# A change to a kernel

A Trainium2 kernel in raw Bass. Each change is traced through the code before it is run; then its result is given, and at the end why.

## The inputs

From the reference program:

~~~python
kernel_name = 'mk_gnn_ffn_d1_gnn_r8_cb85c2'
~~~

The reference program's inputs, by name, type and shape:

~~~text
x: float32 [384, 1024]
src: int32 [6144]
dst: int32 [6144]
edge_type_5: int32 [6144]
L0_gnn_edge_type_weights: float32 [4]
L0_gnn_wq: float32 [1024, 1024]
L0_gnn_bq: float32 [1024]
L0_gnn_wk: float32 [1024, 1024]
L0_gnn_bk: float32 [1024]
L0_gnn_wv: float32 [1024, 1024]
L0_gnn_bv: float32 [1024]
L0_gnn_wiq: float32 [1024, 1024]
L0_gnn_biq: float32 [1024]
L0_gnn_wik: float32 [1024, 1024]
L0_gnn_bik: float32 [1024]
L0_gnn_wiv: float32 [1024, 1024]
L0_gnn_biv: float32 [1024]
L0_gnn_wo: float32 [1024, 1024]
L0_gnn_bo: float32 [1024]
L0_ffn_q_w: float32 [1024, 1024]
L0_ffn_k_w: float32 [1024, 1024]
L0_ffn_v_w: float32 [64, 1024, 128]
L0_ffn_o_w: float32 [64, 128, 1024]
L0_ffn_sel_v_w: float32 [64, 1024]
L0_ffn_sel_o_w: float32 [64, 1024]
L0_ffn_route_scale: float32 [1]
~~~

## The kernel

This version passes the check below. Parts that the changes do not touch are left out, as marked.

~~~python
import concourse.bass as bass
from concourse import mybir
from contextlib import ExitStack
P = 128
N = 384
NT = N // P
D = 1024
KT = D // P
HALF = D // 2
EDGES = 6144
CHUNKS = EDGES // P
GD = 64
PAIRS = D // P
FH = 8
FE = 8
# ... lines 16 to 20 left out
RING = 3
U_PAIR = 3 * PAIRS
U_WO = U_PAIR + 3 * PAIRS
U_ROUTER = U_WO + 8
U_HEAD = U_ROUTER + 1
# ... lines 26 to 50 left out
PLACE = {name: U_HEAD + n for n, name in enumerate(laid_out())}
UNITS = U_HEAD + len(PLACE)
R = {name: U_HEAD + n for n, name in enumerate(ring_order())}
assert U_ROUTER % RING == 2
# ... lines 55 to 60 left out
YF = ((3, 4), (5, 6))
OF_LAST = ((5, 6, 7), (0, 1, 2))
STAGES = 9
SOLO = 3
PIECE = CHUNKS // PAIRS
REPEATED = 2.0 ** 20
# ... lines 67 to 73 stand in the diff
    return 0 if h else 1
def act_rows(n):
    return n // SLOTS * (SLOTS + SOLO) + n % SLOTS + min(n % SLOTS, SOLO)
def dve_rows(n):
    return n // SLOTS * (SLOTS - SOLO) + max(n % SLOTS - SOLO, 0)
def landed(h, b):
# ... lines 80 to 82 left out
class Tally:
# ... lines 84 to 90 left out
    def enter(self, turn, per_turn):
        self.start, self.per_turn = self.n, per_turn
        self.turns = turn * per_turn
# ... lines 94 to 96 left out
def gnn_switch_kernel(nc, x_in, units, biases, bo, edge_type_weights, route_scale, edge_cols, src_row, dst_row, out):
# ... lines 98 to 101 left out
    with ctx:
# ... lines 103 to 107 left out
        w_hi = sb("w_hi", [P, RING, D], f32r)
        w_lo = sb("w_lo", [P, RING, D], f32r)
        hT_hi, hT_lo = sb("hT_hi", [P, KT, N], f32r), sb("hT_lo", [P, KT, N], f32r)
        large = sb("large", [P, 6 * KT * N], f32r)
        qT_hi, qT_lo, kT_hi, kT_lo, vT_hi, vT_lo = (
            large[:, a * KT * N:(a + 1) * KT * N].rearrange("p (k n) -> p k n", k=KT) for a in range(6))
# ... lines 114 to 131 left out
        chosen = spare[:, 544:640].bitcast(bf16).rearrange("p (t g) -> p t g", t=NT)
# ... lines 133 to 155 left out
        bias = sb("bias", [P, 6, KT], fp32)
# ... lines 157 to 182 left out
        ahead = diagonal[:].bitcast(bf16)[:, 0:P]
        ones = diagonal[:].bitcast(bf16)[:, P:2 * P]
# ... lines 185 to 193 left out
        bank = [ctx.enter_context(nc.psum_tensor(f"bank{i}", [P, 512], fp32)) for i in range(8)]
# ... lines 195 to 199 left out
        hi_ready, unit_used = sem("hi_ready"), sem("unit_used")
# ... lines 201 to 207 left out
        tile_done, act_warm, last_normed = sem("tile_done"), sem("act_warm"), sem("last_normed")
# ... lines 209 to 227 left out
        chosen_ready, ranks_done, ranks_copied = sem("chosen_ready"), sem("ranks_done"), sem("ranks_copied")
# ... lines 229 to 236 left out
        fq_hi_done, fq_lo_done, fk_hi_done, fk_lo_done = (sem("fq_hi_done"), sem("fq_lo_done"), sem("fk_hi_done"),
                                                          sem("fk_lo_done"))
        v_gated, fv_hi_done, fv_lo_done = sem("v_gated"), sem("fv_hi_done"), sem("fv_lo_done")
        f_scores, f_max, f_exp, f_norm = sem("f_scores"), sem("f_max"), sem("f_exp"), sem("f_norm")
        f_probs_T, f_pT_hi, f_pT_lo = sem("f_probs_T"), sem("f_pT_hi"), sem("f_pT_lo")
        f_context, context_ready = sem("f_context"), sem("context_ready")
# ... lines 243 to 266 left out
        def _(sp):
# ... lines 268 to 271 left out
            for f in range(2):
                cols = slice(f * HALF, (f + 1) * HALF)
# ... lines 274 to 283 left out
            for t, others in enumerate((slice(1, 3), slice(0, 3, 2), slice(0, 2))):
                sp.dma_start(mask_blocks[:, t, others, :],
                             no_edge.unsqueeze(1).to_broadcast([P, 2, P])).then_inc(no_edge_landed, 16)
            with sp.Fori(1, U_PAIR // RING) as turn:
                for s in range(RING):
                    sp.wait_ge(lo_ready[s], turn)
                    sp.dma_start(w_raw[:, s, :], units[turn * RING + s]).then_inc(raw_landed[s], 16)
            with sp.Fori(U_PAIR // RING, U_PAIR // RING + 4) as turn:
                for s in range(RING):
                    sp.wait_ge(lo_ready[s], turn)
                    sp.dma_start(w_raw[:, s, :], units[turn * RING + s]).then_inc(raw_landed[s], 16)
            sp.wait_ge(zeros_ready, 1)
            sp.dma_start(sums_dram[N:2 * N, :].rearrange("(p r) d -> p (r d)", p=P).rearrange("p (c d) -> p c d", d=P),
                         zeros[:].unsqueeze(1).to_broadcast([P, 3 * KT, P])).then_inc(zeros_landed, 16)
            sp.dma_start(slots_dram.rearrange("(a p) d -> p a d", p=P),
                         zeros[:].unsqueeze(1).to_broadcast([P, SLOTS, P])).then_inc(zeros_landed, 16)
            with sp.Fori(U_PAIR // RING + 4, U_HEAD // RING) as turn:
                for s in range(RING):
                    sp.wait_ge(lo_ready[s], turn)
                    sp.dma_start(w_raw[:, s, :], units[turn * RING + s]).then_inc(raw_landed[s], 16)
# ... lines 304 to 321 left out
            def load_slots(h):
                sp.wait_ge(gated_rows_landed, 16 * 6 * (h + 1))
                if h:
                    for b in (1, 2):
                        sp.wait_ge(y_landed[b], landed(h, b))
                sp.dma_start(slots, slots_dram.rearrange("(a p) d -> p a d", p=P)).then_inc(slots_landed, 16)
# ... lines 328 to 337 left out
            for h in range(1, FH):
                for i in range(1, 4):
                    load_unit("v", h, i)
                load_out(h - 1, 0)
                load_unit("v", h, 4)
                load_out(h - 1, 1)
                load_out(h - 1, 2)
                load_unit("v", h, 5)
                load_unit("v", h, 6)
# ... lines 347 to 354 stand in the diff
                load_unit(*(("k", h + 1) if h < FH - 1 else ("d", 1)))
                load_unit(*(("v", h + 1, 0) if h < FH - 1 else ("d", 2)))
            for i in range(3, 8):
                load_unit("d", i)
            for f in range(2):
                for t in range(NT):
                    sp.wait_ge(out_added, 2 * NT + NT * f + t + 1)
                    sp.dma_start(out_tiles[:, t, f * HALF:(f + 1) * HALF],
                                 x[:, t, f * HALF:(f + 1) * HALF]).then_inc(out_stored, 16)
            sp.wait_ge(out_stored, 16 * 2 * NT)
        @block.gpsimd
        def _(pool):
            pool.memset(minus_half[:], -0.5).then_inc(pool_consts, 1)
            pool.memset(ident[:], 0.0).then_inc(pool_step, 1)
# ... lines 369 to 376 stand in the diff
                                       ALU.pow).then_inc(pool_step, 1)
                    pool.wait_ge(pool_step, 3 + turn + n)
                    pool.tensor_tensor(shift[:, t:t + 1], neg_mean[:, t:t + 1], rstd[:, t:t + 1],
                                       ALU.mult).then_inc(rstd_ready, 1)
            def make_lo(u, s):
                pool.wait_ge(hi_ready, u + 1)
                pool.tensor_tensor(w_lo[:, s, :], w_raw[:, s, :], w_hi[:, s, :].bitcast(fp32),
                                   ALU.subtract).then_inc(lo_ready[s], 1)
# ... lines 385 to 390 left out
            pool.wait_ge(pool_step, 3)
            pool.affine_select(out=diagonal[:], in_=no_edge, compare_op=ALU.not_equal, fill=0.0,
                               base=0, pattern=[[-1, P]], channel_multiplier=1).then_inc(pool_consts, 1)
            pool.affine_select(out=later, in_=later, compare_op=ALU.is_gt, fill=0.0, base=0,
                               pattern=[[1, PIECE * P]], channel_multiplier=-1).then_inc(pool_consts, 1)
# ... lines 396 to 402 stand in the diff
            pool.memset(v2_hi[:].bitcast(fp32), 0.0).then_inc(v2_cleared, 1)
            pool.memset(v2_lo[:].bitcast(fp32), 0.0).then_inc(v2_cleared, 1)
            pool.memset(zeros[:], 0.0).then_inc(zeros_ready, 1)
            pool.wait_ge(weights_ready, 1)
            pool.wait_ge(no_edge_landed, 16 * 2 * NT)
            for j in range(PAIRS):
# ... lines 409 to 413 left out
                make_lo(3 * j + 6, 0)
            make_lo(U_PAIR + 4, 1)
            make_lo(U_PAIR + 5, 2)
            pool.memset(ahead, 1.0).then_inc(pool_step, 1)
            pool.memset(ones, 1.0).then_inc(ffn_consts, 1)
            pool.iota(count_i[:], pattern=[[1, P]], base=0, channel_multiplier=0).then_inc(ffn_consts, 1)
            pool.iota(row_i[:], pattern=[[1, 1]], base=0, channel_multiplier=1).then_inc(ffn_consts, 1)
            for c in range(6):
                pool.memset(block_of[:, c:c + 1], float(c - 8)).then_inc(ffn_consts, 1)
# ... lines 423 to 432 stand in the diff
                pool.wait_ge(hi_ready, r + 1)
                pool.tensor_tensor(w_lo[:, s, :], w_raw[:, s, :], w_hi[:, s, :].bitcast(fp32),
                                   ALU.subtract).then_inc(lo_ready[s], 1)
            def scatter_rows(h, k, t):
                if k == 0 and t == 0:
                    pool.wait_ge(gated_rows_ready, 6 * (h + 1))
# ... lines 439 to 462 left out
            lo_of("q", 0)
            lo_of("k", 0)
            for i in range(8):
                lo_of("v", 0, i)
            lo_of("q", 1)
            lo_of("k", 1)
            lo_of("v", 1, 0)
            lo_of("v", 1, 1)
            for h in range(1, FH):
                if h == 1:
                    lo_of("v", 1, 2)
                    lo_of("v", 1, 3)
                for t in range(NT):
                    scatter_rows(h - 1, 0, t)
# ... lines 477 to 483 stand in the diff
                for i in range(5 if h == 1 else 4, 8):
                    lo_of("v", h, i)
                if h < FH - 1:
                    lo_of("q", h + 1)
                    lo_of("k", h + 1)
                else:
                    lo_of("d", 0)
                    lo_of("d", 1)
                for i in range(SLOTS):
                    add_rows(h - 1, i)
            for i in range(3, 8):
                lo_of("d", i)
        @block.scalar
        def _(act):
# ... lines 498 to 500 left out
            for dst, src in ((etw[:], edge_type_weights.partition_broadcast(P)), (bias[:], biases),
                             (rs[:], route_scale.partition_broadcast(P))):
                act.dma_start(dst, src).then_inc(consts_landed, 16)
            def hi_at(base, step, per):
                first, turn = base
                u = first + step
                s = u % RING
                landed = 16 * (u // RING + 1)
                act.wait_ge(raw_landed[s], turn * (16 * per // RING) + landed)
                act.wait_ge(unit_used, turn * per + (u - (RING - 1)))
                act.activation(w_hi[:, s, :], w_raw[:, s, :], ACT.Copy).then_inc(hi_ready, 1)
            def hi_fixed(u, fresh=False):
                s = u % RING
                act.wait_ge(raw_landed[s], 16 * (u // RING + 1))
                if not fresh:
                    act.wait_ge(unit_used, u - (RING - 1))
                act.activation(w_hi[:, s, :], w_raw[:, s, :], ACT.Copy).then_inc(hi_ready, 1)
            def normalise(turn, t):
                act.wait_ge(rstd_ready, turn * NT + t + 1)
                act.activation(normed[:, t, :], x[:, t, :], ACT.Identity, scale=rstd[:, t:t + 1],
                               bias=shift[:, t:t + 1]).then_inc(normed_ready, 1)
            def hT_his(turn, t):
                for f in range(2):
                    n = 2 * t + f
                    act.wait_ge(normed_T, turn * LN_STEPS + n + 1)
                    act.activation(hT_hi[:, 4 * f:4 * f + 4, t * P:(t + 1) * P],
                                   bank[LN_BANKS[n]][:].rearrange("p (k n) -> p k n", k=4),
                                   ACT.Copy).then_inc(hT_hi_done, 1)
# ... lines 529 to 533 left out
            hi_fixed(0, fresh=True)
            hT_his(0, 0)
            hT_his(0, 1)
            hT_his(0, 2)
            hi_fixed(1, fresh=True)
            act.wait_ge(etw_abs_ready, 1)
            act.activation(w8[:], etw_abs[:], ACT.Exp, scale=-1.0).then_inc(etw_exp, 1)
            hi_fixed(2, fresh=True)
# ... lines 542 to 546 left out
            with act.Fori(0, PAIRS) as j:
                for i, dst in enumerate((qT_hi, kT_hi, vT_hi)):
                    act.wait_ge(unit_used, j * 3 + i + 1)
                    act.activation(dst[:, j, :], bank[i][:, 0:N], ACT.Identity,
                                   bias=bias[:, i, bass.ds(j, 1)]).then_inc(qkv_hi_done, 1)
# ... lines 552 to 555 left out
            def q2_hi_of(turn, b):
                act.wait_ge(unit_used, U_PAIR + 1 + turn * 3)
                act.activation(q2_hi[:], bank[6][:, 0:N], ACT.Identity, bias=b).then_inc(q2_hi_done, 1)
            def k2_hi_of(turn, b, at=6):
                act.wait_ge(unit_used, U_PAIR + 2 + turn * 3)
                act.activation(k2_hi[:], bank[at][:, 0:N], ACT.Identity, bias=b).then_inc(k2_hi_done, 1)
# ... lines 562 to 571 left out
            def exp_of(pair, head):
                act.wait_ge(max_ready, pair * 2 + head + 1)
                for t in range(NT):
                    c = NT * head + t
                    act.activation(S[:, c, :], S[:, c, :], ACT.Exp, bias=neg_mx[:, c:c + 1],
# ... lines 577 to 580 left out
            q2_hi_of(0, bias[:, 3, 0:1])
            hi_fixed(U_PAIR + 3)
            k2_hi_of(0, bias[:, 4, 0:1], 0)
            hi_fixed(U_PAIR + 4)
# ... lines 585 to 589 left out
            with act.Fori(1, PAIRS) as j:
                hi_at((U_PAIR, j), 2, 3)
                q2_hi_of(j, bias[:, 3, bass.ds(j, 1)])
                v2_hi_of(j - 1)
                pT_hi_of(j - 1, 0)
                hi_at((U_PAIR, j), 3, 3)
                pT_hi_of(j - 1, 1)
                k2_hi_of(j, bias[:, 4, bass.ds(j, 1)])
                hi_at((U_PAIR, j), 4, 3)
                oT_hi_of(j - 1, j - 1)
                exp_of(j, 0)
                exp_of(j, 1)
            hi_fixed(U_WO + 2)
            pT_hi_of(PAIRS - 1, 0)
            v2_hi_of(PAIRS - 1)
            hi_fixed(U_WO + 3)
# ... lines 606 to 619 stand in the diff
            act.activation(route[:, 0].rearrange("p g e -> p (g e)"), bank[RF][:, 0:N], ACT.Exp,
                           scale=-1.0).then_inc(router_exp, 1)
            def f_hi_of(dst, b, done, need):
                act.wait_ge(unit_used, need)
                act.activation(dst[:], bank[b][:, 0:N], ACT.Copy).then_inc(done, 1)
            def f_exp_of(head):
                if head > 1:
                    act.wait_ge(y_landed[0], landed(head - 1, 0))
                for t in range(NT):
                    act.wait_ge(f_max, head * NT + t + 1)
                    act.activation(F[:, t, :], bank[SF[t]][:, 0:N], ACT.Exp, bias=neg_mx[:, t:t + 1],
                                   scale=FFN_SCALE, accum_out=row_sum[:, t:t + 1]).then_inc(f_exp, 1)
            def fv_hi_of(head):
                act.wait_ge(v_gated, head * 6 + 6)
# ... lines 634 to 638 left out
            def context_of(head):
                act.wait_ge(f_context, head + 1)
                act.activation(context, bank[context_bank(head)][:, 0:N], ACT.Copy).then_inc(context_ready, 1)
            def hi_ring(*name):
# ... lines 643 to 645 left out
                act.wait_ge(unit_used, r - (RING - 1))
                act.activation(w_hi[:, s, :], w_raw[:, s, :], ACT.Copy).then_inc(hi_ready, 1)
# ... lines 648 to 745 left out
        def _(dve):
# ... lines 747 to 757 left out
            def hT_los(turn, t):
                for f in range(2):
                    n = 2 * t + f
                    dve.wait_ge(hT_hi_done, turn * LN_STEPS + n + 1)
                    to = (slice(None), slice(4 * f, 4 * f + 4), slice(t * P, (t + 1) * P))
                    dve.tensor_tensor(hT_lo[to], bank[LN_BANKS[n]][:].rearrange("p (k n) -> p k n", k=4),
                                      hT_hi[to].bitcast(fp32), ALU.subtract).then_inc(hT_lo_done, 1)
# ... lines 765 to 787 left out
            for t in range(NT):
                hT_los(0, t)
            def make_lo(turn, s):
                dve.wait_ge(hi_ready, turn * RING + (s + 1))
                dve.tensor_tensor(w_lo[:, s, :], w_raw[:, s, :], w_hi[:, s, :].bitcast(fp32),
                                  ALU.subtract).then_inc(lo_ready[s], 1)
            make_lo(0, 1)
            dve.wait_ge(etw_exp, 1)
            dve.tensor_scalar(w8[:], w8[:], 1.0, None, ALU.add).then_inc(etw_exp1, 1)
            def qkv_lo_of(j, i, dst, hi):
                dve.wait_ge(qkv_hi_done, j * 3 + i + 1)
                dve.scalar_tensor_tensor(dst[:, j, :], bank[i][:, 0:N], bias[:, i, bass.ds(j, 1)],
# ... lines 800 to 804 left out
            def repeats(j, first, end):
                dve.wait_ge(keys_made, j + 1)
                for c in range(first, end):
# ... lines 808 to 844 left out
            make_lo(1, 1)
            qkv_lo_of(0, 2, vT_lo, vT_hi)
            with dve.Fori(1, PAIRS) as j:
# ... lines 848 to 850 left out
                make_lo(j, 2)
# ... lines 852 to 856 left out
                make_lo(j + 1, 1)
                qkv_lo_of(j, 2, vT_lo, vT_hi)
            step.leave(PAIRS - 1)
            make_lo(PAIRS, 2)
# ... lines 861 to 887 left out
            def norm_of(pair, head):
                cs = slice(NT * head, NT * head + NT)
# ... lines 890 to 895 left out
            def v2T_of(pair, b):
                dve.wait_ge(unit_used, pair * 3 + (U_PAIR + 3))
                dve.tensor_scalar(v2T, bank[7][:, 0:N], b, None, ALU.add).then_inc(v2T_ready, 1)
# ... lines 899 to 901 left out
            def k2_lo_of(pair, b, at=6):
                dve.wait_ge(k2_hi_done, pair + 1)
                split_lo(k2_lo[:], bank[at][:, 0:N], k2_hi[:], b, k2_lo_done)
            def oT_lo_of(pair, at):
                dve.wait_ge(oT_hi_done, pair + 1)
                split_lo(oT_lo[:, at, :], bank[7][:, 0:N], oT_hi[:, at, :], None, oT_lo_done)
# ... lines 908 to 916 stand in the diff
                step.enter(j - 1, 14)
                q2_lo_of(j, bias[:, 3, bass.ds(j, 1)])
                v2_lo_of(j - 1)
                pT_lo_of(j - 1, 0)
                pT_lo_of(j - 1, 1)
                k2_lo_of(j, bias[:, 4, bass.ds(j, 1)])
# ... lines 923 to 927 left out
                v2T_of(j, bias[:, 5, bass.ds(j, 1)])
            step.leave(PAIRS - 1)
            pT_lo_of(PAIRS - 1, 0)
            v2_lo_of(PAIRS - 1)
            pT_lo_of(PAIRS - 1, 1, 0)
            oT_lo_of(PAIRS - 1, PAIRS - 1)
# ... lines 934 to 939 stand in the diff
            dve.wait_ge(out_added, NT)
            for t in range(NT):
                layer_stats(t, 0)
            for t in range(NT):
                if t < NT - 1:
                    dve.wait_ge(tile_done, t + 1)
                else:
                    dve.wait_ge(unit_used, U_WO + 8)
                add_gnn(1, t)
# ... lines 949 to 955 stand in the diff
            top1, top2, rank, total, scale1, scale2 = (best[:, a, :] for a in range(6))
            def spread(a):
                return a.unsqueeze(2).to_broadcast([P, G, FE])
            dve.wait_ge(router_exp, 1)
            step.add(dve.tensor_scalar(ranked, probs, 1.0, None, ALU.add))
            settled()
# ... lines 962 to 997 left out
            dve.tensor_tensor(chosen.rearrange("p t (g e) -> p t g e", e=FE), of_outputs(pick1), of_outputs(pick2),
                              ALU.add).then_inc(chosen_ready, 1)
            ranks = route[:, 5].rearrange("p g e -> p (g e)")[:, 0:4 * FH * FE]
            rank_of = ranks[:, 0:NT * FH * FE].rearrange("p (t g e) -> p t g e", t=NT, e=FE)
            total_of = ranks[:, NT * FH * FE:].rearrange("p (g e) -> p g e", e=FE)
# ... lines 1003 to 1009 left out
                "p (t g e) -> p t g e", t=NT, e=FE) for a in range(2))
            below = route[:, 1].rearrange("p g e -> p (g e)")[:, 0:FH * OVER * FE].rearrange(
                "p (g i e) -> p g i e", i=OVER, e=FE)
            found = route[:, 3].rearrange("p g e -> p (g e)")[:, 0:FH * OVER]
            def every_tile(a):
# ... lines 1015 to 1021 stand in the diff
                step.add(dve.tensor_copy(row[:], row_i[:]))
                step.add(dve.tensor_scalar(expert, desc[:], -1.0, float(FE), ALU.mult, ALU.add))
                dve.wait_ge(ranks_copied, 1)
                step.add(dve.tensor_scalar(sum_a, total_of, float(P), None, ALU.is_gt))
                settled()
                step.add(dve.scalar_tensor_tensor(over, total_of, float(2 * P), sum_a, ALU.is_gt, ALU.add))
# ... lines 1028 to 1072 left out
            def gate_values(head, g, need):
                dve.wait_ge(unit_used, need)
                for ts in ((0,), (1, 2)):
                    for e in range(4):
                        settled()
                        for t in ts:
# ... lines 1079 to 1087 left out
                            else:
                                ins.then_inc(v_gated, 1)
                dve.wait_ge(v_gated, head * 6 + 3 * g + 3)
# ... lines 1091 to 1097 left out
            def f_norm_of(head):
                dve.wait_ge(f_exp, head * NT + NT)
# ... lines 1100 to 1107 left out
            def f_pT_lo_of(head, banks=TF):
                for m in range(NT):
                    dve.wait_ge(f_pT_hi, head * NT + m + 1)
                    split_lo(pT_lo[:, 0, m, :], bank[banks[m]][:, 0:N], pT_hi[:, 0, m, :], None, f_pT_lo)
            def lo_of(*name):
                r = R[name]
                s = r % RING
                dve.wait_ge(hi_ready, r + 1)
                dve.tensor_tensor(w_lo[:, s, :], w_raw[:, s, :], w_hi[:, s, :].bitcast(fp32),
                                  ALU.subtract).then_inc(lo_ready[s], 1)
# ... lines 1118 to 1123 left out
            def k_lo(h):
                f_lo_of(k2_lo, k2_hi, k_bank(h), fk_hi_done, fk_lo_done, h)
# ... lines 1126 to 1140 left out
            def find_rows(h):
                dve.wait_ge(rows_found, h + 1)
                step.add(dve.tensor_scalar(in_tile[:, 0, :], bank[5][:, SLOTS:2 * SLOTS], float(P), 1024.0, ALU.mult,
                                           ALU.add))
                settled()
                dve.tensor_tensor(row_of[:, h, :], in_tile[:, 0, :], bank[5][:, 0:SLOTS],
                                  ALU.add).then_inc(rows_known, 1)
# ... lines 1148 to 1172 left out
            def add_out(f, need, banks):
                dve.wait_ge(unit_used, need)
# ... lines 1175 to 1189 left out
            for h in range(1, FH):
                q_lo(h)
                if h == 1:
                    find_slots()
                else:
                    lo_of("v", h, 1)
# ... lines 1196 to 1201 stand in the diff
                lo_out(h - 1, 0)
                make_hots(h - 1)
                for n in range(1, 4):
                    lo_out(h - 1, n)
                gate_values(h, 0, R["v", h, 3] + 1)
                f_pT_lo_of(h)
                lo_out(h - 1, 4)
# ... lines 1209 to 1217 stand in the diff
                for i in range(SOLO, SLOTS - 3):
                    y_out(h - 1, i)
                    if i == 6:
                        lo_of(*(("v", h + 1, 0) if h < FH - 1 else ("d", 2)))
                if h < FH - 1:
                    gate_rows_of(h)
# ... lines 1224 to 1255 left out
            for t in range(NT):
                if t < NT - 1:
                    dve.wait_ge(tile_done, NT - 1 + t + 1)
                else:
                    dve.wait_ge(unit_used, R["d", 7] + 1)
                add_out_tile(1, t, OF_LAST[1])
        @block.tensor
        def _(pe):
            def three(dst, a_hi, a_lo, b_hi, b_lo, first, last):
                pe.matmul(dst, a_hi, b_hi, start=first, stop=False)
                pe.matmul(dst, a_hi, b_lo, start=False, stop=False)
                return pe.matmul(dst, a_lo, b_hi, start=False, stop=last)
            def unit_ready(turns, u):
                pe.wait_ge(lo_ready[u % RING], turns + (u // RING + 1))
                return u % RING
            def column_unit(turns, u, dst, b_hi, b_lo):
                s = unit_ready(turns, u)
                for k in range(KT):
                    c = slice(k * P, (k + 1) * P)
                    last = three(dst[:, 0:N], w_hi[:, s, c], w_lo[:, s, c], b_hi[:, k, :], b_lo[:, k, :], k == 0,
                                 k == KT - 1)
                last.then_inc(unit_used, 1)
            def row_unit(turns, u, banks, a_hi, a_lo, i, third=None, second_half=None):
                s = unit_ready(turns, u)
                for kk in range(2):
                    c = slice(kk * HALF, (kk + 1) * HALF)
                    if kk and second_half:
                        pe.wait_ge(*second_half)
                    for t in range(NT):
                        tok = slice(t * P, (t + 1) * P)
# ... lines 1286 to 1288 left out
                        last = three(bank[banks[t]][:, 0:HALF], a_hi[:, k, tok], a_lo[:, k, tok], w_hi[:, s, c],
                                     w_lo[:, s, c], k == 0, k == KT - 1)
                last.then_inc(unit_used, 1)
            def closing_row_unit(u, banks, a_hi, a_lo):
                s = unit_ready(0, u)
                for t in range(NT):
                    tok = slice(t * P, (t + 1) * P)
                    for kk in range(2):
                        c = slice(kk * HALF, (kk + 1) * HALF)
                        k = 6 + kk
                        last = three(bank[banks[t]][:, 0:HALF], a_hi[:, k, tok], a_lo[:, k, tok], w_hi[:, s, c],
                                     w_lo[:, s, c], False, k == KT - 1)
                    last.then_inc(unit_used if t == NT - 1 else tile_done, 1)
            def turn(dst, src):
                return pe.transpose(dst, src, ident[:])
            def normed_turns(turns, t):
                if turns == 0 and t == NT - 1:
                    pe.wait_ge(last_normed, 1)
                else:
                    pe.wait_ge(normed_ready, turns * (NT - 1) + t + 1)
                for f in range(2):
                    n = 2 * t + f
                    for kk in range(4):
                        k = 4 * f + kk
                        last = turn(bank[LN_BANKS[n]][:, kk * P:(kk + 1) * P], normed[:, t, k * P:(k + 1) * P])
                    last.then_inc(normed_T, 1)
            pe.wait_ge(pool_consts, 2)
            for t in range(NT):
                normed_turns(0, t)
            pe.wait_ge(hT_lo_done, LN_STEPS)
            for i in range(3):
                column_unit(0, i, bank[i], hT_hi, hT_lo)
            with pe.Fori(1, PAIRS) as j:
                for i in range(3):
                    pe.wait_ge(qkv_lo_done, j * 3 + (i - 2))
                    column_unit(j, i, bank[i], hT_hi, hT_lo)
            def scores_of(pair):
                pe.wait_ge(q2_lo_done, pair + 1)
                pe.wait_ge(k2_lo_done, pair + 1)
                for t in range(NT):
                    tok = slice(t * P, (t + 1) * P)
                    for n, (a, b) in enumerate(((q2_hi, k2_hi), (q2_hi, k2_lo), (q2_lo, k2_hi))):
                        for head in range(2):
                            p = slice(GD * head, GD * head + GD)
                            last = pe.matmul(bank[NT * head + t][:, 0:N], a[p, tok], b[p, :], start=n == 0,
                                             stop=n == 2)
                            if n == 2:
                                last.then_inc(scores_done, 1)
            def probs_of(pair, head, group=None):
                banks = NT * (head if group is None else group)
                pe.wait_ge(norm_done, pair * 6 + NT * head + NT)
                for m in range(NT):
                    for t in range(NT):
                        last = turn(bank[banks + m][:, t * P:(t + 1) * P],
                                    S[:, NT * head + t, m * P:(m + 1) * P])
                    last.then_inc(probs_T, 1)
            def values_back(pair):
                pe.wait_ge(v2T_ready, pair + 1)
                for t in range(NT):
                    last = turn(bank[7][:, t * P:(t + 1) * P], v2T[:, t * P:(t + 1) * P])
                last.then_inc(v2_back, 1)
            def attend(pair):
                pe.wait_ge(v2_lo_done, pair + 1)
                pe.wait_ge(pT_lo_done, pair * 6 + 6)
                for head in range(2):
                    c = slice(GD * head, GD * head + P)
                    for m in range(NT):
                        last = three(bank[7][:, 0:N], v2_hi[:, m, c], v2_lo[:, m, c], pT_hi[:, head, m, :],
                                     pT_lo[:, head, m, :], head == 0 and m == 0, head == 1 and m == NT - 1)
                last.then_inc(pair_out, 1)
            pe.wait_ge(qkv_lo_done, PAIRS * 3 - 2)
            column_unit(0, U_PAIR, bank[6], qT_hi, qT_lo)
# ... lines 1361 to 1368 stand in the diff
                column_unit(j, U_PAIR, bank[6], qT_hi, qT_lo)
                values_back(j - 1)
                probs_of(j - 1, 0)
                probs_of(j - 1, 1)
                pe.wait_ge(q2_lo_done, j + 1)
                column_unit(j, U_PAIR + 1, bank[6], kT_hi, kT_lo)
                attend(j - 1)
                scores_of(j)
                pe.wait_ge(oT_lo_done, j)
                column_unit(j, U_PAIR + 2, bank[7], vT_hi, vT_lo)
            def project(n, second_half=None):
                row_unit(0, U_WO + n, WO_BANKS[n // 4], oT_hi, oT_lo, n % 4,
                         second_half=second_half)
            pe.wait_ge(max_ready, PAIRS * 2)
            project(0)
            probs_of(PAIRS - 1, 0)
            values_back(PAIRS - 1)
            project(1)
            pe.wait_ge(pT_lo_done, PAIRS * 6 - NT)
            probs_of(PAIRS - 1, 1, 0)
            project(2)
# ... lines 1390 to 1407 stand in the diff
                for k in range(KT):
                    c = slice(k * P, (k + 1) * P)
                    s = U_ROUTER % RING
# ... lines 1411 to 1417 stand in the diff
            router(0)
            normed_turns(1, 2)
            router(1)
            router(2).then_inc(unit_used, 1)
            def value_unit(h, i):
                g = i // 4
                third = (v_gated, h * 6 + 1) if g else None
                row_unit(0, R["v", h, i], VF[g], hT_hi, hT_lo, i % 4, third)
            def f_scores_of(head):
                pe.wait_ge(fq_lo_done, head + 1)
                pe.wait_ge(fk_lo_done, head + 1)
                for t in range(NT):
                    tok = slice(t * P, (t + 1) * P)
                    three(bank[SF[t]][:, 0:N], q2_hi[:, tok], q2_lo[:, tok], k2_hi[:], k2_lo[:], True,
                          True).then_inc(f_scores, 1)
            def f_probs_of(head, banks=TF):
                pe.wait_ge(f_norm, head * NT + NT)
                for m in range(NT):
                    for t in range(NT):
                        last = turn(bank[banks[m]][:, t * P:(t + 1) * P], F[:, t, m * P:(m + 1) * P])
                    last.then_inc(f_probs_T, 1)
            def f_attend(head):
                pe.wait_ge(fv_lo_done, head + 1)
                for m in range(NT):
                    pe.wait_ge(f_pT_lo, head * NT + m + 1)
                    last = three(bank[context_bank(head)][:, 0:N], v2_hi[:, m, 0:P],
                                 v2_lo[:, m, 0:P], pT_hi[:, 0, m, :], pT_lo[:, 0, m, :], m == 0, m == NT - 1)
                last.then_inc(f_context, 1)
            def context_turns(h):
                pe.wait_ge(context_ready, h + 1)
                for t in range(NT):
                    last = turn(bank[turned_bank(h)][:, t * P:(t + 1) * P], context[:, t * P:(t + 1) * P])
                last.then_inc(context_T, 1)
# ... lines 1451 to 1464 stand in the diff
                dst = turned(chunk)
                if chunk == 2:
                    pe.wait_ge(gcT_lo_done, 4 * h + 1)
                for j in range(4 if chunk < 3 else 1):
                    last = turn(dst[:, j * P:(j + 1) * P], slots[:, 4 * chunk + j, :])
# ... lines 1470 to 1485 left out
            def output_tile(h, i):
                n = h * SLOTS + i
                if i == 0:
                    pe.wait_ge(v_gated, 6 * (h + 1) + 3)
# ... lines 1490 to 1497 left out
                c = slice(i % 4 * P, (i % 4 + 1) * P)
# ... lines 1499 to 1505 left out
                for f in range(2):
# ... lines 1507 to 1510 left out
                    last = three(bank[YF[i % 2][f]][:], a_hi, a_lo, b_hi, b_lo, True, True)
                last.then_inc(y_done, 1)
            def gated_turns(e):
# ... lines 1514 to 1516 left out
                for t in range(NT):
                    last = turn(bank[1 + e % 2][:, t * P:(t + 1) * P], gated[:, e % 2, t * P:(t + 1) * P])
                last.then_inc(gated_T, 1)
            column_unit(0, R["q", 0], bank[q_bank(0)], hT_hi, hT_lo)
            column_unit(0, R["k", 0], bank[k_bank(0)], hT_hi, hT_lo)
            pe.wait_ge(router_exp, 1)
            for i in range(4):
                value_unit(0, i)
            f_scores_of(0)
            value_unit(0, 4)
            rank_outputs()
# ... lines 1528 to 1549 stand in the diff
                    value_unit(h, i)
                f_probs_of(h)
                pe.wait_ge(gated_rows_ready, 6 * h)
                value_unit(h, 4)
                value_unit(h, 5)
                if h == 1:
                    value_unit(h, 6)
                pe.wait_ge(f_pT_lo, NT * (h + 1))
# ... lines 1558 to 1576 left out
                if h < FH - 1:
                    column_unit(0, R["q", h + 1], bank[q_bank(h + 1)], hT_hi, hT_lo)
                    column_unit(0, R["k", h + 1], bank[k_bank(h + 1)], hT_hi, hT_lo)
            def dense_unit(n):
                u = R["d", n]
                f, i = n // 4, n % 4
                s = unit_ready(0, u)
                for kk in range(2):
                    k = 2 * i + kk
                    c = slice(kk * HALF, (kk + 1) * HALF)
                    pe.wait_ge(gc_lo_done, k + 1)
                    for t in range(NT):
                        tok = slice(t * P, (t + 1) * P)
                        last = three(bank[OF_LAST[f][t]][:, 0:HALF], gc_at(gc_his, k)[:, tok], gc_at(gc_los, k)[:, tok],
                                     w_hi[:, s, c], w_lo[:, s, c], k == 0, k == KT - 1)
                last.then_inc(unit_used, 1)
# ... lines 1593 to 1603 left out
            s = unit_ready(0, R["d", 7])
            for t in range(NT):
                tok = slice(t * P, (t + 1) * P)
                for kk in range(2):
                    c = slice(kk * HALF, (kk + 1) * HALF)
                    last = three(bank[OF_LAST[1][t]][:, 0:HALF], gc_at(gc_his, 6 + kk)[:, tok], gc_at(gc_los, 6 + kk)[:, tok],
                                 w_hi[:, s, c], w_lo[:, s, c], False, kk == 1)
                last.then_inc(unit_used if t == NT - 1 else tile_done, 1)
def kernel(**inputs):
# ... lines 1613 to 1618 left out
    def column_units(w):
        o = w.shape[0] // P
        return w.reshape(o, P, KT, P).transpose(0, 3, 2, 1).reshape(o, P, D)
# ... lines 1622 to 1641 left out
    arrays = {
        "x": a["x"],
        "units": np.concatenate(lots),
        "biases": np.stack([g[n].reshape(KT, P).T for n in ("bq", "bk", "bv", "biq", "bik", "biv")], axis=1),
# ... lines 1646 to 1661 left out
~~~

## The check

Each version is built for the chip and then run in the instruction-level simulator with its race detector on. The run must end, and the outputs must be finite and agree with the reference within bounds. A version can fail by a data race, a semaphore race, a deadlock, NaN or inf, wrong values, a read of memory that it has not written, or a refusal by the build. The simulator fills memory that was never written with NaN and refuses most reads of bytes that still belong to an earlier tile.

## Change 1, to the kernel above

~~~diff
--- before.py
+++ after.py
@@ -67,7 +67,7 @@
 def q_bank(h):
     return 3 if h == 1 else 1
 def k_bank(h):
-    return 7
+    return 1 if h == 1 else 7
 def context_bank(h):
     return 2 if h else 0
 def turned_bank(h):
@@ -347,8 +347,11 @@
                 load_out(h - 1, 3)
                 load_out(h - 1, 4)
                 load_unit("v", h, 7)
-                load_slots(h - 1)
+                if h > 1:
+                    load_slots(h - 1)
                 load_out(h - 1, 5)
+                if h == 1:
+                    load_slots(0)
                 load_unit(*(("q", h + 1) if h < FH - 1 else ("d", 0)))
                 load_out(h - 1, 6)
                 load_out(h - 1, 7)
@@ -369,8 +372,8 @@
             pool.wait_ge(pool_step, 1)
             pool.affine_select(out=ident[:], in_=ident[:], compare_op=ALU.not_equal, fill=1.0, base=0,
                                pattern=[[-1, P]], channel_multiplier=1).then_inc(pool_consts, 1)
-            def rstds_of(turn):
-                for t in range(NT):
+            def rstds_of(turn, first, end):
+                for t in range(first, end):
                     n = turn * NT + t + 1
                     pool.wait_ge(var_ready, n)
                     pool.tensor_tensor(rstd[:, t:t + 1], var_eps[:, t:t + 1], minus_half[:],
@@ -396,7 +399,7 @@
             for e in range(FE):
                 pool.memset(desc[:, e:e + 1], float(FE - e)).then_inc(pool_consts, 1)
             pool.wait_ge(pool_consts, 1)
-            rstds_of(0)
+            rstds_of(0, 0, NT)
             make_lo(0, 0)
             make_lo(2, 2)
             make_lo(3, 0)
@@ -423,10 +426,13 @@
             pool.wait_ge(pool_step, 4 + NT)
             pool.affine_select(out=ahead, in_=ahead, compare_op=ALU.is_gt, fill=0.0, base=0,
                                pattern=[[1, P]], channel_multiplier=-1).then_inc(ffn_consts, 1)
-            with pool.Fori(U_PAIR // RING + 2, U_HEAD // RING) as turn:
+            with pool.Fori(U_PAIR // RING + 2, U_HEAD // RING - 1) as turn:
                 for s in range(RING):
                     make_lo(turn * RING + s, s)
-            rstds_of(1)
+            make_lo(U_WO + 6, 0)
+            rstds_of(1, 0, 1)
+            make_lo(U_ROUTER, 2)
+            rstds_of(1, 1, NT)
             def lo_of(*name):
                 r = R[name]
                 s = r % RING
@@ -477,7 +483,6 @@
                 if h == 1:
                     lo_of("v", 1, 4)
                 else:
-                    lo_of("v", h, 2)
                     lo_of("v", h, 3)
                 for t in range(NT):
                     scatter_rows(h - 1, 1, t)
@@ -606,14 +611,15 @@
             pT_hi_of(PAIRS - 1, 1, 0)
             hi_fixed(U_WO + 4)
             oT_hi_of(PAIRS - 1, PAIRS - 1)
-            for u in range(U_WO + 5, U_ROUTER + 1):
+            for u in range(U_WO + 5, U_ROUTER):
                 hi_fixed(u)
             normalise(1, 0)
+            hT_his(1, 0)
+            hi_fixed(U_ROUTER)
             normalise(1, 1)
-            hT_his(1, 0)
+            hi_fixed(U_ROUTER + 1)
+            hT_his(1, 1)
             normalise(1, 2)
-            hT_his(1, 1)
-            hi_fixed(U_ROUTER + 1)
             hT_his(1, 2)
             hi_fixed(U_ROUTER + 2)
             act.wait_ge(unit_used, U_ROUTER + 1)
@@ -908,9 +914,9 @@
             dve.wait_ge(rows_landed, 32 * (PAIRS + 1))
             q2_lo_of(0, bias[:, 3, 0:1])
             k2_lo_of(0, bias[:, 4, 0:1], 0)
-            v2T_of(0, bias[:, 5, 0:1])
             max_of(0, 0)
             max_of(0, 1)
+            v2T_of(0, bias[:, 5, 0:1])
             norm_of(0, 0)
             norm_of(0, 1)
             with dve.Fori(1, PAIRS) as j:
@@ -934,6 +940,7 @@
             def add_gnn(f, t):
                 dve.tensor_tensor(x[:, t, f * HALF:(f + 1) * HALF], bank[WO_BANKS[f][t]][:, 0:HALF],
                                   x[:, t, f * HALF:(f + 1) * HALF], ALU.add).then_inc(out_added, 1)
+            make_lo((U_WO + 7) // RING, 1)
             dve.wait_ge(unit_used, U_WO + 4)
             for t in range(NT):
                 add_gnn(0, t)
@@ -949,7 +956,9 @@
                 dve.wait_ge(out_added, NT + t + 1)
                 layer_stats(t, 1)
                 layer_moments(t)
-            for t in range(NT):
+                if t == 1:
+                    hT_los(1, 0)
+            for t in range(1, NT):
                 hT_los(1, t)
             G = NT * GROUPS
             probs, ranked, pick1, rest, pick2 = (route[:, a] for a in range(5))
@@ -1015,7 +1024,7 @@
                 return a.unsqueeze(1).to_broadcast([P, NT, FH, FE])
             def copy_ranks():
                 dve.wait_ge(ranks_done, 1)
-                dve.tensor_copy(ranks, bank[7][:, 0:4 * FH * FE]).then_inc(ranks_copied, 1)
+                dve.tensor_copy(ranks, bank[3][:, 0:4 * FH * FE]).then_inc(ranks_copied, 1)
             def find_shifts():
                 dve.wait_ge(ffn_consts, 10)
                 step.add(dve.tensor_copy(count, count_i[:]))
@@ -1196,6 +1205,8 @@
                 k_lo(h)
                 if h == 1:
                     gate_rows_of(0)
+                else:
+                    lo_of("v", h, 2)
                 gate_copy(h)
                 f_max_of(h)
                 f_norm_of(h)
@@ -1209,9 +1220,12 @@
                 lo_out(h - 1, 5)
                 for chunk in (0, 1, 3):
                     gcT_lo_of(h - 1, chunk)
+                if h == 1:
+                    find_rows(0)
                 lo_out(h - 1, 6)
                 lo_out(h - 1, 7)
-                find_rows(h - 1)
+                if h > 1:
+                    find_rows(h - 1)
                 gate_values(h, 1, R["v", h, 7] + 1)
                 gcT_lo_of(h - 1, 2)
                 fv_lo_of(h)
@@ -1361,8 +1375,14 @@
             pe.wait_ge(qkv_lo_done, PAIRS * 3 - 1)
             column_unit(0, U_PAIR + 1, bank[0], kT_hi, kT_lo)
             pe.wait_ge(qkv_lo_done, PAIRS * 3)
-            column_unit(0, U_PAIR + 2, bank[7], vT_hi, vT_lo)
-            scores_of(0)
+            s = unit_ready(0, U_PAIR + 2)
+            for k in range(KT):
+                c = slice(k * P, (k + 1) * P)
+                last = three(bank[7][:, 0:N], w_hi[:, s, c], w_lo[:, s, c], vT_hi[:, k, :], vT_lo[:, k, :], k == 0,
+                             k == KT - 1)
+                if k == 2:
+                    scores_of(0)
+            last.then_inc(unit_used, 1)
             pe.wait_ge(v2_cleared, 2)
             with pe.Fori(1, PAIRS) as j:
                 pe.wait_ge(k2_lo_done, j)
@@ -1390,18 +1410,20 @@
             attend(PAIRS - 1)
             project(3, (oT_lo_done, PAIRS))
             project(4)
-            project(5)
-            s_6, s_7 = unit_ready(0, U_WO + 6), unit_ready(0, U_WO + 7)
             for t in range(NT):
                 tok = slice(t * P, (t + 1) * P)
-                for k in range(4, KT):
-                    s = s_7 if k > 5 else s_6
+                if t == NT - 1:
+                    normed_turns(1, 0)
+                for k in range(2, KT):
+                    u = U_WO + 4 + k // 2
+                    s = unit_ready(0, u) if t == 0 and k % 2 == 0 else u % RING
                     c = slice(k % 2 * HALF, (k % 2 + 1) * HALF)
                     last = three(bank[WO_BANKS[1][t]][:, 0:HALF], oT_hi[:, k, tok], oT_lo[:, k, tok], w_hi[:, s, c],
                                  w_lo[:, s, c], False, k == KT - 1)
-                    if t == NT - 1 and k == 5:
+                    if t == NT - 1 and k % 2:
                         last.then_inc(unit_used, 1)
-                last.then_inc(unit_used if t == NT - 1 else tile_done, 1)
+                if t < NT - 1:
+                    last.then_inc(tile_done, 1)
             def router(t):
                 pe.wait_ge(hT_lo_done, LN_STEPS + 2 * t + 2)
                 tok = slice(t * P, (t + 1) * P)
@@ -1411,7 +1433,6 @@
                     last = three(bank[RF][:, tok], hT_hi[:, k, tok], hT_lo[:, k, tok], w_hi[:, s, c], w_lo[:, s, c],
                                  k == 0, k == KT - 1)
                 return last
-            normed_turns(1, 0)
             normed_turns(1, 1)
             pe.wait_ge(lo_ready[U_ROUTER % RING], U_ROUTER // RING + 1)
             pe.wait_ge(out_added, 2 * NT)
@@ -1451,14 +1472,14 @@
             def rank_outputs():
                 pe.wait_ge(chosen_ready, 1)
                 pe.wait_ge(ffn_consts, 10)
-                pe.wait_ge(f_exp, NT)
+                pe.wait_ge(v_gated, NT)
                 groups = FH * FE
                 for t in range(NT):
                     for before in range(t + 1):
-                        pe.matmul(bank[7][:, t * groups:(t + 1) * groups], ahead if before == t else ones,
+                        pe.matmul(bank[3][:, t * groups:(t + 1) * groups], ahead if before == t else ones,
                                   chosen[:, before, :], start=before == 0, stop=before == t)
                 for t in range(NT):
-                    last = pe.matmul(bank[7][:, NT * groups:(NT + 1) * groups], ones, chosen[:, t, :], start=t == 0,
+                    last = pe.matmul(bank[3][:, NT * groups:(NT + 1) * groups], ones, chosen[:, t, :], start=t == 0,
                                      stop=t == NT - 1)
                 last.then_inc(ranks_done, 1)
             def slot_turns(h, chunk):
@@ -1528,22 +1549,22 @@
             value_unit(0, 5)
             value_unit(0, 6)
             value_unit(0, 7)
+            f_probs_of(0)
             pe.wait_ge(ranks_copied, 1)
-            f_probs_of(0)
-            pe.wait_ge(v_gated, NT)
             column_unit(0, R["q", 1], bank[q_bank(1)], hT_hi, hT_lo)
-            pe.wait_ge(f_pT_lo, NT)
+            pe.wait_ge(v_gated, 2 * NT)
             column_unit(0, R["k", 1], bank[k_bank(1)], hT_hi, hT_lo)
             f_attend(0)
             for h in range(1, FH):
-                pe.wait_ge(context_ready, h)
                 if h == 1:
                     pe.wait_ge(fq_lo_done, 2)
                 else:
+                    pe.wait_ge(context_ready, h)
                     pe.wait_ge(y_act, act_rows(SLOTS * (h - 1)))
                     pe.wait_ge(y_dve, dve_rows(SLOTS * (h - 1)))
                 value_unit(h, 0)
                 if h == 1:
+                    pe.wait_ge(fk_lo_done, 2)
                     context_turns(0)
                 f_scores_of(h)
                 for i in range(1, 4):
~~~

### Trace

1. The diff in order.
- `k_bank(1)` goes from bank 7 to bank 1.
- SP: `load_slots(0)` moves behind `load_out(0, 5)`.
- Pool: `rstds_of` takes a range. The `Fori` ends one turn earlier. Units `U_WO + 6` and `U_ROUTER` are made singly. `v,h,2` leaves Pool for h >= 2.
- ACT: normalise, `hT_his` and `hi_fixed` are reordered.
- DVE: `v2T_of(0)` goes behind the two `max_of`. A `make_lo` for unit `U_WO + 7` is added. `hT_los(1,0)` moves earlier. Ranks are read from bank 3. `lo_of("v",h,2)` is added. `find_rows(0)` moves earlier.
- PE: `scores_of(0)` runs inside unit `U_PAIR + 2`. The tail of W_o covers units 53 to 55 per tile, with `normed_turns(1,0)` inside it. Ranks go to bank 3. Waits change around `q,1`, `k,1` and `context_turns(0)`.

2. Constants: PAIRS = 8, U_PAIR = 24, U_WO = 48, U_ROUTER = 56, U_HEAD = 57. The Pool loop now runs turns 10 to 17, units 30 to 53. Pool then makes 54 (slot 0) and 56 (slot 2). Unit 55 is DVE's: `make_lo(18, 1)` waits `hi_ready` 56, equal to u+1. Each unit is made exactly once.

3. Can the two engines' increments of `lo_ready[1]` mix? Pool's 18th is for unit 52. DVE's 19th needs hi of 55, which waits `unit_used` 53, so PE has consumed unit 52 and its lo. The 20th, unit 58, needs `unit_used` 56, hence unit 55 used. The increments are ordered.

4. PE tail. After `project(4)`, `unit_used` is 53. At t=0, k=2, 4, 6 name units 53, 54, 55. Their hi copies need `unit_used` 51, 52, 53, all met. DVE makes lo 55 ahead of its wait on `unit_used` 52, and nothing before 53 depends on a later DVE instruction in the printed lines. At t=2, k=3, 5, 7 raise `unit_used` to 54, 55, 56; tiles 0 and 1 raise `tile_done`. DVE's waits (1, 2, then 56) match.

5. Is there a cycle through `normed_turns(1, 0)` at t=2? It waits `normed_ready` 3. ACT's `normalise(1,0)` waits `rstd_ready` 4; Pool gives that after make_lo(54) and `var_ready` 4; DVE gives that after `tile_done` 1, which PE raised at t=0. ACT then does `hT_his(1,0)` on `normed_T` 7 and 8, raised by those transposes, and only then `hi_fixed(56)`, needing `unit_used` 54 from k=3. Pool's make_lo(56) follows, then `rstds_of(1,1,3)`. `normalise(1,1)` follows hi 56 on ACT, so Pool is not stuck. `hi_fixed(57)` needs 55 and `hT_his(1,1)` needs `normed_turns(1,1)`, which needs only `normalise(1,1)`. DVE's `hT_los(1,0)` at t=1 needs hT_hi 7 and 8, which need nothing later from DVE. No cycle. `pool_step` in `rstds_of(1)` starts at 3+1+4 = 8 after 7, unchanged.

6. Do early transposes hit a live bank? `LN_BANKS` and `WO_BANKS` are left out. Earlier, `normed_turns(1,0)` also had no wait for `add_gnn(1,1)` or `(1,2)`, and DVE performs both after `layer_moments(0)`. Banks LN[0] and LN[1] therefore had to differ from WO[1][1] and WO[1][2], the only ones still live now. Should oT share bytes with hT, ACT and DVE write tile 0's columns while PE reads tile 2's; tile 0's reads precede the transposes. That access closes either way.

7. Slots of w_raw: SP reloads slot 1 only at `lo_ready[1]` 19, now DVE's, so the read is complete. w_hi slot 2 is rewritten for 56 after unit 53 is used.

8. `scores_of(0)` inside unit 26. It waits q2_lo and k2_lo, which rest on `unit_used` 25 and 26. hi 27 and hi 28 need 25 and 26. None needs 27. DVE's `rows_landed` wait stands in front; its Pool loop ends with make_lo(27), needing only 25, although its scatter lines are left out. Scores write banks 0 to 5 while bank 7 keeps its own open group; the Trainium skill (PSUM) says a start clears bits of its own bank only. Bank 0's previous content is released by k2_lo. `scores_of` has its own local `last`. DVE now does max before v2T; scores are issued mid-unit and the unit then finishes without DVE. `values_back(0)` still waits `v2T_ready`.

9. Ranks in bank 3. The new wait is `v_gated` 3. Is bank 3 in VF[1], being filled meanwhile? Earlier, `q,1` went to bank 3 with `v_gated` 3 as its only wait on the gates, so bank 3 is likely not a bank that `gate_values(0, 1)` still reads. It also cannot be in TF, since that same column unit had no `f_pT_lo` wait. `copy_ranks` on DVE cannot sit before `gate_values(0,0)`: PE already needed `v_gated` 1 in `value_unit(0,4)` before the ranks, and one call gives all three. `q,1` waits `ranks_copied`. `f_probs_of(0)` no longer collides with ranks in bank 7; k of head 0 left bank 7 by `fk_lo_done`.

10. `k,1` in bank 1. Its wait is `v_gated` 6, with `f_pT_lo` removed. Could bank 1 be in TF? VF[0] excludes 1 and 7, because `value_unit(0,0)` follows q,0 and k,0 unguarded. VF[1] is written straight after `f_probs_of(h)`, so it excludes TF. A wait on all six gates fits bank 1 lying in VF[1], but the table is unseen. Next, `value_unit(1, 0)` uses VF[0], not bank 1, and q's bank 3 is released by `fq_lo_done` 2. `context_turns(0)` and the scores wait `fk_lo_done` 2. DVE's `k_lo(1)` precedes `gate_rows_of(0)`, so on DVE the turned context is not needed first; ACT's order there is left out.

11. `context_ready` is gone before `value_unit(1,0)`. Context of head 0 is in bank 0, later ones in bank 2. `context_turns(0)` waits for it itself. Whether bank 0 is in VF[0] is not printed; nothing shown puts it there.

12. `lo_of("v", h, 2)` on DVE: hi needs `unit_used` R-2, so it asks for no use of v,h,0. It would hang only if ACT made this hi after `f_exp_of(h)`; that order is left out. Pool skips exactly the same unit for h >= 2 and keeps it for h = 1. Later increments in that slot need the unit to be used.

13. SP and `find_rows(0)`: DVE reaches `lo_out(0,5)` before any `gcT_lo_of(0, ...)`, so loading unit 5 first blocks nothing printed. `find_rows(0)` waits `rows_found`; its PE matmuls use bank 5, which YF also uses, so they plausibly precede the output tiles that need the last lo_out. `load_slots(0)` keeps its wait on 96.

14. Weighing: no printed line yields a fault, and added waits match moved banks. The riskiest new access is `k,1` into bank 1, closed by `pe.wait_ge(v_gated, 2 * NT)` and, for its successor, `pe.wait_ge(fk_lo_done, 2)`. Remaining doubt is a hang or bank race through unseen ACT order and bank tables. The forecast is a pass.

Verdict before the run: it passes the check (chance of passing: 77 in 100).

### Result

The version passed the check.

## Why change 1 passed

A near version deadlocked:

~~~text
DeadlockException: Deadlock detected!
simulate(): machine quiescent with 56 timeline(s) still parked — deadlock:
  core 0 I-167: parked on SemWait { wait: SyncWait { sync_type: semaphore, id: 107, ant_name: Some("lo_ready2"), wait_mode: sem_ge_imm, wait_value: Some(19), wait_reg: None }, receive_overhead_ns: 0 }
  core 0 I-1818: parked on SemWait { wait: SyncWait { sync_type: semaphore, id: 118, ant_name: Some("rstd_ready"), wait_mode: sem_ge_imm, wait_value: Some(4), wait_reg: None }, receive_overhead_ns: 8 }
[cut]
~~~

From that version to this one:

~~~diff
--- before.py
+++ after.py
@@ -373,6 +373,6 @@
             pool.affine_select(out=ident[:], in_=ident[:], compare_op=ALU.not_equal, fill=1.0, base=0,
                                pattern=[[-1, P]], channel_multiplier=1).then_inc(pool_consts, 1)
-            def rstds_of(turn):
-                for t in range(NT):
+            def rstds_of(turn, first, end):
+                for t in range(first, end):
                     n = turn * NT + t + 1
                     pool.wait_ge(var_ready, n)
@@ -400,5 +400,5 @@
                 pool.memset(desc[:, e:e + 1], float(FE - e)).then_inc(pool_consts, 1)
             pool.wait_ge(pool_consts, 1)
-            rstds_of(0)
+            rstds_of(0, 0, NT)
             make_lo(0, 0)
             make_lo(2, 2)
@@ -427,8 +427,11 @@
             pool.affine_select(out=ahead, in_=ahead, compare_op=ALU.is_gt, fill=0.0, base=0,
                                pattern=[[1, P]], channel_multiplier=-1).then_inc(ffn_consts, 1)
-            with pool.Fori(U_PAIR // RING + 2, U_HEAD // RING) as turn:
+            with pool.Fori(U_PAIR // RING + 2, U_HEAD // RING - 1) as turn:
                 for s in range(RING):
                     make_lo(turn * RING + s, s)
-            rstds_of(1)
+            make_lo(U_WO + 6, 0)
+            rstds_of(1, 0, 1)
+            make_lo(U_ROUTER, 2)
+            rstds_of(1, 1, NT)
             def lo_of(*name):
                 r = R[name]
@@ -938,4 +941,5 @@
                 dve.tensor_tensor(x[:, t, f * HALF:(f + 1) * HALF], bank[WO_BANKS[f][t]][:, 0:HALF],
                                   x[:, t, f * HALF:(f + 1) * HALF], ALU.add).then_inc(out_added, 1)
+            make_lo((U_WO + 7) // RING, 1)
             dve.wait_ge(unit_used, U_WO + 4)
             for t in range(NT):
@@ -953,7 +957,8 @@
                 layer_stats(t, 1)
                 layer_moments(t)
-                if t < NT - 1:
-                    hT_los(1, t)
-            hT_los(1, NT - 1)
+                if t == 1:
+                    hT_los(1, 0)
+            for t in range(1, NT):
+                hT_los(1, t)
             G = NT * GROUPS
             probs, ranked, pick1, rest, pick2 = (route[:, a] for a in range(5))
~~~

The easiest place to break is the loop between ACT and Pool around `normalise(1, 0)`. ACT runs `normalise(1, 0)`, which waits `rstd_ready` 4, and only afterwards `hi_fixed(U_ROUTER)`, which raises `hi_ready` to 57.

In the near version Pool's loop ran `make_lo` through unit 56 before `rstds_of(1)`. That last `make_lo` waits `hi_ready` 57, so ACT waited for Pool and Pool for ACT. The message fits: one timeline is parked on `rstd_ready` 4. Another is parked on `lo_ready2` 19, the increment for unit 56, which is likely SP waiting to reload that slot. Pool's own wait is not in the printed part of the message.

This version ends the loop at unit 53 and puts `rstds_of(1, 0, 1)` between `make_lo(U_WO + 6, 0)` and `make_lo(U_ROUTER, 2)`. ACT then gets `rstd_ready` 4 before unit 56 is asked for. The rule is in the code: each engine blocks at its waits in program order, so no wait may depend on something its own later instruction enables.

Unit 55 on DVE and the later `hT_los(1, 0)` are not needed to break this cycle. They likely serve overlap; neither alone was run.

The trace in hindsight. The forecast was right. Step 5 decided it: it follows ACT, Pool, PE and DVE around `normalise(1,0)` and places "Pool's make_lo(56)" after the first rstd, exactly the order the near version lacked. Its counts recount: `rstd_ready` 4, `normed_ready` 3, `hi_fixed(56)` at `unit_used` 54, `pool_step` 8.

Step 14 names `k,1` into bank 1 as the riskiest access, whereas the near version failed at the place step 5 closed.

Steps 6, 9, 10 and 11 infer bank tables that are left out; steps 8, 12 and 13 rest on left-out scatter, ACT or `rows_found` lines. The pass settles those doubts for the simulator's check, not for a chip.

To carry over. When a change moves one engine's step ahead of its weight copy, check that the other engine's queue produces what the moved step awaits before it waits for that copy.
